# A change to a kernel

A Trainium2 kernel in raw Bass. Each change is traced through the code before it is run; then its result is given, and at the end why.

## The inputs

From the reference program:

~~~python
kernel_name = 'mk_adaln_d1_jaxref_r8_ff96c9'
~~~

The reference program's inputs, by name, type and shape:

~~~text
L0_attn_x: float32 [16, 256, 128]
L0_attn_w_q: float32 [128, 128]
L0_attn_w_k: float32 [128, 128]
L0_attn_w_v: float32 [128, 128]
L0_attn_w_o: float32 [128, 128]
L0_ffn_k0: bool [256, 512]
L0_ffn_k1: bool [512, 512]
L0_ffn_k2: bool [512, 128]
L0_ffn_s0: float32 []
L0_ffn_s1: float32 []
L0_ffn_s2: float32 []
L0_c: float32 [16, 128]
L0_wmod: float32 [128, 768]
~~~

## The kernel

This version passes the check below. Parts that the changes do not touch are left out, as marked.

~~~python
import concourse.bass as bass
from concourse import mybir
from contextlib import ExitStack
import numpy as np
BATCHES, SEQ, EMB, HEADS = 16, 256, 128, 16
HEAD_DIM = EMB // HEADS
HIDDEN = 512
LANES = 128
TILES = SEQ // LANES
PARTS = 3
PRODUCTS = [(0, 0), (0, 1), (0, 2), (1, 0), (1, 1), (2, 0)]
STACK = len(PRODUCTS) * HEAD_DIM
SCORE_ROWS = STACK + PARTS
MCOLS = PARTS * HEADS
RING = 4
# ... lines 16 to 21 left out
class Batch:
    def __init__(self, turn, k):
        self.turn, self.k = turn, k
        self.slot, self.pair = k % RING, k % 2
        self.known = k if isinstance(turn, int) else None
    def plus(self, d):
        return Batch(self.turn, self.k + d)
    def exists(self):
        return self.known is None or 0 <= self.known < BATCHES
    def number(self):
        return self.turn * RING + self.k
    def count(self, each, extra):
        return self.turn * (RING * each) + (self.k * each + extra)
    def in_slot(self, each):
        return self.turn * each + (self.k // RING + 1) * each
    def capped(self, ahead):
        n = self.count(1, ahead)
        return min(n, BATCHES) if isinstance(n, int) else n
def wait(engine, sem, value):
    if not isinstance(value, int) or value > 0:
        engine.wait_ge(sem, value)
def adaln_block(nc: bass.Bass, x, wq, wk, wv, wo, rope, eye, c_t, wmod, k0, k1, k2, scales, out):
# ... lines 44 to 48 left out
    with ctx:
        def sb(name, shape, dt=f32):
            return ctx.enter_context(nc.sbuf_tensor(name, shape, dt))
        def ps(name, shape):
            return ctx.enter_context(nc.psum_tensor(name, shape, f32))
        def sem(name):
            return ctx.enter_context(nc.semaphore(name))
        X = sb("X", [LANES, BATCHES, TILES, EMB])
        WQ = sb("WQ", [EMB, 2, EMB])
        WK = sb("WK", [EMB, 2, EMB])
        WV = sb("WV", [EMB, EMB])
        WO = sb("WO", [EMB, EMB])
        ROPE = sb("ROPE", [LANES, 2, 2 * SEQ])
        EYE = sb("EYE", [LANES, LANES])
        EYEB = sb("EYEB", [LANES, LANES], bf16)
        CT = sb("CT", [EMB, BATCHES])
        SILU = sb("SILU", [EMB, 3, BATCHES])
        WMOD = sb("WMOD", [EMB, 6 * EMB])
        MOD = sb("MOD", [EMB, 6, BATCHES])
        GATE = sb("GATE", [EMB, 4, 2, BATCHES])
        SCALE = sb("SCALE", [LANES, 3])
# ... lines 70 to 72 left out
        BN = sb("BN", [LANES, TILES, 6])
        MEANVAR = sb("MEANVAR", [LANES, 2, TILES, 2])
        CONST = sb("CONST", [LANES, 3, GROUP])
        LN = sb("LN", [LANES, 4, TILES])
        XH = sb("XH", [LANES, TILES, EMB])
        HT = sb("HT", [EMB, SEQ])
# ... lines 79 to 85 stand in the diff
        NREST = sb("NREST", [LANES, TILES, 2, HEADS // 2])
        NPART = sb("NPART", [LANES, TILES, LANES], bf16)
        MROW = sb("MROW", [MCOLS, SEQ], bf16)
        PT = sb("PT", [LANES, 2 * QUAD, TILES, SEQ])
        OTS = sb("OTS", [LANES, HEADS // QUAD, SEQ])
        RDEN = sb("RDEN", [LANES, TILES, HEADS])
        YN = sb("YN", [LANES, TILES, EMB])
        YT = sb("YT", [EMB, SEQ])
        OE = sb("OE", [EMB, SEQ])
        U0 = sb("U0", [EMB, 2, HIDDEN], u8)
        U1 = sb("U1", [LANES, BLOCKS, HIDDEN], u8)
        U2 = sb("U2", [LANES, BLOCKS, EMB], u8)
        W0 = sb("W0", [EMB, HIDDEN], f32r)
        W1 = sb("W1", [LANES, BLOCKS, HIDDEN], f32r)
        W2 = sb("W2", [LANES, BLOCKS, EMB], f32r)
# ... lines 101 to 103 left out
        FXH = sb("FXH", [LANES, GROUP, EMB])
        FH = sb("FH", [EMB, 2, SEQ])
        WDIFF = sb("WDIFF", [EMB, HIDDEN])
        FHHI = sb("FHHI", [EMB, 2 * SEQ], f32r)
        FHLO = sb("FHLO", [EMB, 2 * SEQ], f32r)
        HI = [sb(f"HI{n}", [LANES, BLOCKS, GROUP * LANES], f32r) for n in range(2)]
        LO = [sb(f"LO{n}", [LANES, BLOCKS, GROUP * LANES], f32r) for n in range(2)]
        FY = sb("FY", [EMB, 2, SEQ])
        OUT = sb("OUT", [LANES, GROUP, EMB])
        S1 = [ps(f"S1{n}", [LANES, TILES, SEQ]) for n in range(3)]
        S2 = [ps(f"S2{n}", [LANES, TILES, SEQ]) for n in range(2)]
        OT = ps("OT", [LANES, 2, SEQ])
        PA = ps("PA", [LANES, 2 * SEQ])
# ... lines 117 to 127 stand in the diff
        q_ready, k_ready, v_ready, v_copied = sem("q_ready"), sem("k_ready"), sem("v_ready"), sem("v_copied")
        turned_q, turned_k, sum_ready = sem("turned_q"), sem("turned_k"), sem("sum_ready")
        part1, rest_ready, part2, part3 = sem("part1"), sem("rest_ready"), sem("part2"), sem("part3")
        stack_ready = [sem(f"stack_ready{n}") for n in range(RING)]
        mrows_ready = [sem(f"mrows_ready{n}") for n in range(RING)]
        s1_ready, max_ready, mpart_step, mparts_ready = sem("s1_ready"), sem("max_ready"), sem("mpart_step"), sem("mparts_ready")
        mT_ready, mT_copied = sem("mT_ready"), sem("mT_copied")
        s2_ready, exp_ready, pv_ready, ot_copied = sem("s2_ready"), sem("exp_ready"), sem("pv_ready"), sem("ot_copied")
        y_turned, rden_ready, y_normed = sem("y_turned"), sem("rden_ready"), sem("y_normed")
        yT_ready, yT_copied, o_ready, o_gated = sem("yT_ready"), sem("yT_copied"), sem("o_ready"), sem("o_gated")
        o_turned, x1_ready = sem("o_turned"), sem("x1_ready")
        fw_ready = sem("fw_ready")
        f_bn, f_stats, f_ln_step, f_ln = sem("f_bn"), sem("f_stats"), sem("f_ln_step"), sem("f_ln")
        f_xhat, f_xT, f_hT, f_hhi, f_hlo = sem("f_xhat"), sem("f_xT"), sem("f_hT"), sem("f_hhi"), sem("f_hlo")
        sign_step, wdiff_ready = sem("sign_step"), sem("wdiff_ready")
        block_ready, hi_ready, lo_ready = sem("block_ready"), sem("hi_ready"), sem("lo_ready")
# ... lines 144 to 157 stand in the diff
            return FBANKS[f][:, :, :].rearrange("p a t -> p (a t)")
# ... lines 159 to 185 stand in the diff
                wait(sp, mT_copied, b.count(1, 1))
                for half in range(2):
                    row, n = 64 * half + STACK, PARTS * HEADS // 2
                    sp.dma_start(ST[b.slot][row:row + PARTS, :, 0, :],
                                 MROW[half * n:(half + 1) * n, :]).then_inc(mrows_ready[b.slot], 16)
            def whole_stack(b):
                for last, parts in enumerate((part1, part2, part3)):
                    stack(b, parts, last)
            def iteration(b):
                if b.plus(1).exists():
                    max_rows(b.plus(1))
                if b.plus(3).exists():
                    whole_stack(b.plus(3))
# ... lines 199 to 203 left out
            with sp.Fori(0, 3) as turn:
                for j in range(RING):
                    iteration(Batch(turn, 1 + j))
            for b in range(13, BATCHES):
                iteration(Batch(0, b))
            for g in range(GROUPS):
                sp.wait_ge(out_ready, g + 1)
                sp.dma_start(out_v[:, 2 * g:2 * g + 2, :, :], OUT[:, :, :]).then_inc(out_stored, 16)
            sp.wait_ge(out_stored, 16 * GROUPS)
        @block.gpsimd
# ... lines 214 to 222 stand in the diff
                wait(pool, stats_ready, b.count(1, 1))
                wait(pool, xhat_ready, b.count(1, 0))
                mv = MEANVAR[:, b.pair]
                pool.tensor_tensor(LN[:, 0, :], mv[:, :, 1], CONST[:, 1, 0:TILES], ALU.add).then_inc(ln_step, 1)
                wait(pool, ln_step, b.count(3, 1))
                pool.tensor_tensor(LN[:, 1, :], LN[:, 0, :], CONST[:, 0, 0:TILES], ALU.pow).then_inc(ln_step, 1)
                wait(pool, ln_step, b.count(3, 2))
                pool.tensor_tensor(LN[:, 2, :], mv[:, :, 0], LN[:, 1, :], ALU.mult).then_inc(ln_step, 1)
                wait(pool, ln_step, b.count(3, 3))
                pool.tensor_tensor(LN[:, 3, :], LN[:, 2, :], CONST[:, 2, 0:TILES], ALU.mult).then_inc(ln_ready, 1)
            def rotate_and_split(b):
                wait(pool, turned_k, b.count(1, 1))
# ... lines 235 to 263 stand in the diff
                    iteration(Batch(turn, 1 + j))
            pool.wait_ge(ffn_loaded, 48)
            pool.wait_ge(sign_step, 5)
            pool.tensor_scalar(W1[:, :, :], U1[:, :, :], SIGN2[:, 0, 1:2], SIGN2[:, 1, 1:2],
                               ALU.mult, ALU.add).then_inc(fw_ready, 1)
            pool.tensor_scalar(W2[:, :, :], U2[:, :, :], 2.0, -1.0, ALU.mult, ALU.add).then_inc(fw_ready, 1)
            def f_norm(g):
# ... lines 271 to 273 left out
                pool.tensor_tensor(FLN[:, 0, :], FMV[:, :, 1], CONST[:, 1, :], ALU.add).then_inc(f_ln_step, 1)
# ... lines 275 to 280 left out
            def h_low(g):
                pool.wait_ge(f_hhi, g + 1)
                pool.tensor_tensor(FHLO[:, :], FH[:, :, :].rearrange("p a t -> p (a t)"),
                                   FHHI[:, :].bitcast(f32), ALU.subtract).then_inc(f_hlo, 1)
            for g in range(2):
                f_norm(g)
                h_low(g)
            with pool.Fori(2, GROUPS) as g:
                f_norm(g)
# ... lines 290 to 296 stand in the diff
                wait(act, xT_ready, b.count(1, 0))
                for t in range(TILES):
                    ins = act.activation(XH[:, t, :], X[:, at(b), t, :], ACT.Identity,
                                         bias=LN[:, 3, t:t + 1], scale=LN[:, 1, t:t + 1])
                ins.then_inc(xhat_ready, 1)
            def at(b):
                return b.known if b.known is not None else bass.ds(b.number(), 1)
            def col(tile, j, b):
                n = b.number() if b.known is None else b.known
                return tile[:, j, bass.ds(n, 1)] if b.known is None else tile[:, j, n:n + 1]
# ... lines 307 to 322 stand in the diff
                if h % QUAD == 0:
                    wait(act, pv_ready, b.count(4, h // QUAD - 1))
                act.activation(PT[:, h % (2 * QUAD), :, :], S2[h % 2][:, :, :], ACT.Exp).then_inc(exp_ready, 1)
            def copy_ot(b, half):
                wait(act, pv_ready, b.count(4, 2 * half + 2))
                wait(act, y_turned, b.count(2, 0))
                act.activation(OTS[:, 2 * half:2 * half + 2, :], OT[:, :, :],
                               ACT.Copy).then_inc(ot_copied, 1)
            def copy_yt(b):
                wait(act, yT_ready, b.count(1, 1))
                wait(act, o_ready, b.count(1, 0))
                act.activation(YT[:, :], PB[:, 0:SEQ], ACT.Copy).then_inc(yT_copied, 1)
            def copy_mt(b):
                wait(act, mT_ready, b.count(1, 1))
                if b.k > 0 or b.known is None:
                    before = b.plus(-1)
                    wait(act, mrows_ready[before.slot], before.in_slot(32))
                act.activation(MROW[:, :], MT_PSUM[0:MCOLS, :], ACT.Copy).then_inc(mT_copied, 1)
# ... lines 341 to 346 stand in the diff
                for h in range(HEADS):
                    if b.exists():
                        exps(b, h)
# ... lines 350 to 356 stand in the diff
                    if b.plus(2).exists() and h == 2:
                        copy_v(b.plus(2))
                    if prep.exists():
                        if h == 3:
                            normalise(prep)
                        if h == 5:
                            modulate(prep)
                    if b.exists() and h == 9:
                        copy_ot(b, 0)
                    if b.known == BATCHES - 1 and h == 6:
# ... lines 367 to 378 stand in the diff
            with act.Fori(0, 3) as turn:
                for j in range(RING):
                    iteration(Batch(turn, 1 + j))
            for b in range(13, BATCHES - 1):
                iteration(Batch(0, b))
            def f_mod(g):
# ... lines 385 to 387 left out
                for u in range(2):
                    n = g * 2 + u
                    c = slice(n, n + 1) if isinstance(g, int) else bass.ds(n, 1)
                    ins = act.activation(FH[:, u, :], PA[:, u * SEQ:(u + 1) * SEQ], ACT.Identity,
                                         bias=MOD[:, 3, c], scale=MOD[:, 4, c])
# ... lines 393 to 417 left out
            last = Batch(0, BATCHES - 1)
# ... lines 419 to 430 left out
            with act.Fori(1, GROUPS - 1) as g:
                f_group(g, True)
# ... lines 433 to 446 stand in the diff
                if b.known is not None and b.known < 4:
                    dve.wait_ge(x_loaded[x_chunk(b.known)], 16)
                wait(dve, stats_ready, b.count(1, 0))
                wait(dve, ln_ready, b.count(1, -1))
                for t in range(TILES):
                    dve.bn_stats(BN[:, t, :], X[:, at(b), t, :]).then_inc(bn_ready, 1)
            def aggregate(b):
# ... lines 454 to 474 stand in the diff
                dve.wait_ge(sign_step, 2)
                dve.tensor_tensor(SIZE[:, 0:2], SCALE[:, 0:2], SIGN[:, :], ALU.mult)
                dve.tensor_scalar(SIGN2[:, 0, :], SIGN[:, :], 2.0, None, ALU.mult)
                dve.tensor_scalar(SIGN2[:, 1, :], SIGN[:, :], -1.0, None, ALU.mult).then_inc(sign_step, 1)
                dve.wait_ge(sign_step, 3)
                dve.tensor_scalar(SIZE[:, 2:3], SIZE[:, 0:1], SIZE[:, 1:2], 8.0, ALU.mult, ALU.mult).then_inc(sign_step, 1)
                dve.wait_ge(sign_step, 4)
                dve.tensor_tensor(SIZE[:, 3:4], SIZE[:, 2:3], SCALE[:, 2:3], ALU.mult).then_inc(sign_step, 1)
                dve.wait_ge(sign_step, 5)
                dve.tensor_scalar(MOD[:, 5, :], MOD[:, 5, :], SIZE[:, 3:4], None, ALU.mult).then_inc(mod_step, 1)
# ... lines 485 to 490 stand in the diff
                dve.tensor_tensor(TURNED[:, 1, :], PA[:, :], ROPE[:, 1, :], ALU.mult).then_inc(turned_k, 1)
            def maximum(b, h):
                wait(dve, s1_ready, b.count(HEADS, h + 1))
                if h == 0:
                    wait(dve, mparts_ready, b.count(1, -1))
                dve.tensor_reduce(NMAX[:, b.pair, :, h % 2, h // 2], S1[s1_bank(h)][:, :, :], AX.X, ALU.max,
                                  negate=True).then_inc(max_ready, 1)
            def split_max(b):
                wait(dve, max_ready, b.count(HEADS, HEADS))
                wait(dve, mT_ready, b.count(1, 0))
                if b.known == 0:
                    dve.wait_ge(ones_set, 1)
                nm = NMAX[:, b.pair]
                part = NPART[:, :, 0:MCOLS].rearrange("p t (a c n) -> p t a c n", a=2, c=PARTS)
                dve.tensor_copy(part[:, :, :, 0, :], nm).then_inc(mpart_step, 1)
                wait(dve, mpart_step, b.count(3, 1))
                dve.tensor_tensor(NREST[:, :, :, :], nm, part[:, :, :, 0, :], ALU.subtract).then_inc(mpart_step, 1)
# ... lines 508 to 510 left out
                dve.tensor_tensor(part[:, :, :, 2, :], NREST[:, :, :, :], part[:, :, :, 1, :],
                                  ALU.subtract).then_inc(mparts_ready, 1)
            def normalise_y(b, t):
# ... lines 514 to 517 left out
                dve.reciprocal(RDEN[:, t, :], y[:, :, HEAD_DIM]).then_inc(rden_ready, 1)
                wait(dve, rden_ready, b.count(2, t + 1))
                dve.tensor_tensor(YN[:, t, :].rearrange("p (h d) -> p h d", d=HEAD_DIM), y[:, :, 0:HEAD_DIM],
                                  RDEN[:, t, :].unsqueeze(2).to_broadcast([LANES, HEADS, HEAD_DIM]),
                                  ALU.mult).then_inc(y_normed, 1)
            def add_attention(b):
                wait(dve, o_turned, b.count(1, 1))
                xs = X[:, at(b), :, :] if b.known is not None else X[:, at(b), :, :].rearrange("p o t e -> p (o t) e")
                dve.tensor_tensor(xs, PB[:, 0:SEQ].rearrange("p (t e) -> p t e", t=TILES), xs,
                                  ALU.add).then_inc(x1_ready, 1)
            def iteration(b):
                tail, prep = b.plus(-1), b.plus(3)
                if prep.exists():
                    statistics(prep)
                for h in range(HEADS):
                    m = b.plus(1 + h // LEAD)
                    if prep.exists() and h == 0:
                        wait(dve, bn_ready, prep.count(TILES, TILES))
                    if m.exists():
                        maximum(m, (h + LEAD) % HEADS)
                    if prep.exists() and h == 0:
                        aggregate(prep)
# ... lines 540 to 555 stand in the diff
                        f_aggregate(1)
                    if b.known == BATCHES - 1 and h == 7:
# ... lines 558 to 566 stand in the diff
            def f_statistics(g):
                if not isinstance(g, int) or g > 0:
# ... lines 569 to 576 left out
            def f_normalise(g):
# ... lines 578 to 580 left out
                for t in range(GROUP):
                    ins = dve.tensor_scalar(FXH[:, t:t + 1, :], XF[:, tile_at(g, t), :], FLN[:, 1, t:t + 1],
                                            FLN[:, 3, t:t + 1], ALU.mult, ALU.add)
# ... lines 584 to 587 left out
            def low(g, layer, kb):
                dve.wait_ge(hi_ready, g * 8 + (4 * layer + kb + 1))
                dve.scalar_tensor_tensor(LO[layer][:, kb, :], layer_bank(g, layer, kb), 0.0, HI[layer][:, kb, :].bitcast(f32),
                                         ALU.max, ALU.subtract).then_inc(lo_ready, 1)
            def f_output(g):
# ... lines 593 to 595 left out
                dve.tensor_tensor(OUT[:, :, :], OT[:, :, :].rearrange("p a (t e) -> p (a t) e", e=EMB),
                                  XF[:, tile_at(g, 0, GROUP), :], ALU.add).then_inc(out_ready, 1)
            def f_group(g, ahead):
# ... lines 599 to 610 left out
                    f_aggregate(g + 2)
                low(g, 1, 3)
# ... lines 613 to 637 stand in the diff
                for j in range(RING):
                    iteration(Batch(turn, 1 + j))
            for b in range(13, BATCHES - 1):
# ... lines 641 to 643 left out
            dve.tensor_tensor(WDIFF[:, :], U0[:, 0, :], U0[:, 1, :], ALU.subtract).then_inc(wdiff_ready, 1)
            dve.wait_ge(wdiff_ready, 1)
            dve.tensor_scalar(W0[:, :], WDIFF[:, :], SIGN[:, 0:1], None, ALU.mult).then_inc(fw_ready, 1)
            last = Batch(0, BATCHES - 1)
# ... lines 648 to 659 left out
            dve.wait_ge(x1_ready, BATCHES - 1)
# ... lines 661 to 669 left out
            dve.wait_ge(x1_ready, BATCHES)
            with dve.Fori(1, GROUPS - 2) as g:
                f_group(g, 2)
            f_group(GROUPS - 2, 1)
            f_group(GROUPS - 1, 0)
# ... lines 675 to 690 stand in the diff
            def project(b, w, ready, free, free_at):
                wait(pe, free, free_at)
                for s in range(2):
# ... lines 694 to 703 stand in the diff
                base, n = 64 * (h % 2), h // 2
                if h == 0:
                    wait(pe, stack_ready[b.slot], b.in_slot(16 * STACK_DMAS))
                wait(pe, max_ready, b.count(HEADS, s1_bank_read(h)))
                rows = ST[b.slot][base:base + STACK, n, :, :]
                for t in range(TILES):
                    ins = pe.matmul(S1[s1_bank(h)][:, t, :], rows[:, 0, t * LANES:(t + 1) * LANES], rows[:, 1, :],
                                    start=True, stop=True)
# ... lines 712 to 720 stand in the diff
                                       NPART[:, t, :], EYEB[:, :])
                ins.then_inc(mT_ready, 1)
            def shifted_scores(b, h):
# ... lines 724 to 726 left out
                wait(pe, exp_ready, b.count(HEADS, h - 1))
                rows = ST[b.slot][base:base + SCORE_ROWS, n, :, :]
                for t in range(TILES):
                    ins = pe.matmul(S2[h % 2][:, t, :], rows[:, 1, t * LANES:(t + 1) * LANES], rows[:, 0, :],
                                    start=True, stop=True)
                ins.then_inc(s2_ready, 1)
# ... lines 733 to 739 stand in the diff
                    ins = pe.matmul(OT[32 * c:32 * c + 32, quad % 2, :], VS[b.slot][:, t, h, :],
                                    PT[:, h % (2 * QUAD), t, :], start=(t == 0), stop=(t == TILES - 1))
                if t == TILES - 1:
                    ins.then_inc(pv_ready, 1)
            def turn_y(b, t):
# ... lines 745 to 747 left out
                else:
                    wait(pe, y_normed, b.count(2, 1))
                for q in range(HEADS // QUAD):
                    ins = pe.transpose(PB[:, q * LANES:(q + 1) * LANES], OTS[:, q, t * LANES:(t + 1) * LANES], EYE[:, :])
# ... lines 752 to 758 stand in the diff
            def project_out(b):
# ... lines 760 to 769 stand in the diff
            def iteration(b):
                tail, prep = b.plus(-1), b.plus(3)
                for h in range(HEADS):
                    if b.exists():
                        shifted_scores(b, h)
                    m = b.plus(1 + h // LEAD)
                    if m.exists():
                        scores_for_max(m, (h + LEAD) % HEADS)
                    if tail.exists():
                        if h in (0, 1):
# ... lines 780 to 788 stand in the diff
                        if h == 15:
                            turn_out(tail)
                    if b.exists() and h in (4, 5, 8, 9, 12, 14):
                        weigh_values(b, (h - 4) // QUAD, int(h not in (4, 8, 12)))
                    if b.plus(2).exists() and h == 2:
                        project_v(b.plus(2))
                    if prep.exists():
                        if h == 5:
                            turn_x(prep)
                        if h == 7:
# ... lines 799 to 805 stand in the diff
                            pe.wait_ge(v_copied, BATCHES)
                            pe.wait_ge(o_gated, BATCHES - 2)
                            f_turn(0)
                        if h == 8:
                            pe.wait_ge(max_ready, HEADS * BATCHES)
# ... lines 811 to 815 left out
            def f_turn(g):
# ... lines 817 to 819 left out
                for t in range(GROUP):
                    ins = pe.transpose(PA[:, t * LANES:(t + 1) * LANES], FXH[:, t, :], EYE[:, :])
# ... lines 822 to 845 left out
            def f_layer2(g):
                if not isinstance(g, int) or g > 0:
                    pe.wait_ge(y_gated, g)
                for kb in range(BLOCKS):
                    pe.wait_ge(lo_ready, g * 8 + (kb + 5))
                    pe.matmul(PB[:, :], W2[:, kb, :], HI[1][:, kb, :], start=(kb == 0), stop=False)
                    ins = pe.matmul(PB[:, :], W2[:, kb, :], LO[1][:, kb, :], start=False, stop=(kb == BLOCKS - 1))
                ins.then_inc(y_ready, 1)
            def f_turn_back(g):
# ... lines 855 to 857 left out
                for t in range(GROUP):
                    ins = pe.transpose(OT[:, t // 2, (t % 2) * LANES:(t % 2 + 1) * LANES],
                                       FY[:, t // 2, (t % 2) * LANES:(t % 2 + 1) * LANES], EYE[:, :])
                ins.then_inc(y_back, 1)
            def f_group(g, more):
# ... lines 863 to 867 left out
                f_layer1(g, 2)
                f_layer1(g, 3)
# ... lines 870 to 886 stand in the diff
            iteration(Batch(0, 0))
            with pe.Fori(0, 3) as turn:
                for j in range(RING):
                    iteration(Batch(turn, 1 + j))
            for b in range(13, BATCHES - 1):
                iteration(Batch(0, b))
            last = Batch(0, BATCHES - 1)
# ... lines 894 to 896 left out
            pe.wait_ge(exp_ready, HEADS * BATCHES)
            pe.wait_ge(o_gated, BATCHES - 1)
# ... lines 899 to 910 left out
            pe.wait_ge(x1_ready, BATCHES)
            f_layer2(0)
            pe.wait_ge(o_gated, BATCHES)
# ... lines 914 to 962 left out
~~~

## The check

Each version is built for the chip and then run in the instruction-level simulator with its race detector on. The run must end, and the outputs must be finite and agree with the reference within bounds. A version can fail by a data race, a semaphore race, a deadlock, NaN or inf, wrong values, a read of memory that it has not written, or a refusal by the build. The simulator fills memory that was never written with NaN and refuses most reads of bytes that still belong to an earlier tile.

## Change 1, to the kernel above

~~~diff
--- before.py
+++ after.py
@@ -79,7 +79,7 @@
         TURNED = sb("TURNED", [LANES, 2, 2 * SEQ])
         QK = sb("QK", [LANES, 2, SEQ])
         REST = sb("REST", [LANES, 2, SEQ])
-        QKP = sb("QKP", [LANES, 2, PARTS, SEQ], bf16)
+        QKP = [sb(f"QKP{n}", [LANES, 2, PARTS, SEQ], bf16) for n in range(2)]
         ST = [sb(f"ST{r}", [LANES, HEADS // 2, 2, SEQ], bf16) for r in range(RING)]
         VS = [sb(f"VS{r}", [LANES, TILES, HEADS, 32]) for r in range(RING)]
         NMAX = sb("NMAX", [LANES, 2, TILES, 2, HEADS // 2])
@@ -117,11 +117,12 @@
         PB = ps("PB", [LANES, 2 * SEQ])
         MT_PSUM = PB[:, 0:SEQ // 2].bitcast(bf16)
         FBANKS = S1 + S2
-        x_loaded = [sem(f"x_loaded{n}") for n in range(4)]
-        w_loaded = sem("w_loaded")
+        x_loaded = [sem(f"x_loaded{n}") for n in range(5)]
+        eye_loaded, wqk_loaded, wv_loaded, wo_loaded = sem("eye_loaded"), sem("wqk_loaded"), sem("wv_loaded"), sem("wo_loaded")
+        gates_loaded = sem("gates_loaded")
         mod_loaded = sem("mod_loaded")
         ffn_loaded = sem("ffn_loaded")
-        ones_set, eyeb_set = sem("ones_set"), sem("eyeb_set")
+        ones_set, row_ones_set, eyeb_set = sem("ones_set"), sem("row_ones_set"), sem("eyeb_set")
         c_exp, silu_step, mod_ready, mod_step = sem("c_exp"), sem("silu_step"), sem("mod_ready"), sem("mod_step")
         bn_ready, stats_ready, ln_step, ln_ready = sem("bn_ready"), sem("stats_ready"), sem("ln_step"), sem("ln_ready")
         xhat_ready, xT_ready, hT_ready = sem("xhat_ready"), sem("xT_ready"), sem("hT_ready")
@@ -144,14 +145,14 @@
         y_ready, y_gated, y_back, out_ready, out_stored = (sem("y_ready"), sem("y_gated"), sem("y_back"),
                                                            sem("out_ready"), sem("out_stored"))
         STACK_DMAS = 2 * len(PRODUCTS)
-        X_CHUNKS = [0, 1, 4, 8, 16]
+        X_CHUNKS = [0, 1, 2, 4, 8, 16]
         def s1_bank(h):
             return 1 if h == HEADS - 1 else h % 3
         def s1_bank_read(h):
             before = [g for g in range(h - HEADS, h) if s1_bank(g % HEADS) == s1_bank(h)]
             return before[-1] + 1
         def x_chunk(b):
-            return max(n for n in range(4) if X_CHUNKS[n] <= b)
+            return max(n for n in range(5) if X_CHUNKS[n] <= b)
         def layer_bank(g, layer, f):
             if layer == 0:
                 f = (1, 2, 0, 1)[f] if isinstance(g, int) and g == 0 else (4, 0, 1, 2)[f]
@@ -159,27 +160,32 @@
         block = ctx.enter_context(nc.Block())
         @block.sync
         def _(sp):
-            for n in range(4):
+            def load_x(n):
                 sp.dma_start(X[:, X_CHUNKS[n]:X_CHUNKS[n + 1]], x_v[:, X_CHUNKS[n]:X_CHUNKS[n + 1]]).then_inc(x_loaded[n], 16)
-                if n == 0:
-                    sp.dma_start(CT[:, :], c_t).then_inc(mod_loaded, 16)
-                    sp.dma_start(WMOD[:, :], wmod).then_inc(mod_loaded, 16)
-                    sp.dma_start(SCALE[:, :], scales.to_broadcast([LANES, 3])).then_inc(mod_loaded, 16)
-                    sp.dma_start(EYE[:, :], eye).then_inc(w_loaded, 16)
-                    for dst, src in ((WQ, wq), (WK, wk), (ROPE, rope)):
-                        sp.dma_start(dst[:, :, :], src).then_inc(w_loaded, 16)
-                    for dst, src in ((WV, wv), (WO, wo)):
-                        sp.dma_start(dst[:, :], src).then_inc(w_loaded, 16)
+            load_x(0)
+            sp.dma_start(CT[:, :], c_t).then_inc(mod_loaded, 16)
+            sp.dma_start(WMOD[:, 0:2 * EMB], wmod[:, 0:2 * EMB]).then_inc(mod_loaded, 16)
+            sp.dma_start(EYE[:, :], eye).then_inc(eye_loaded, 16)
+            for dst, src in ((WQ, wq), (WK, wk), (ROPE, rope)):
+                sp.dma_start(dst[:, :, :], src).then_inc(wqk_loaded, 16)
+            load_x(1)
+            sp.dma_start(WV[:, :], wv).then_inc(wv_loaded, 16)
+            sp.dma_start(WMOD[:, 2 * EMB:6 * EMB], wmod[:, 2 * EMB:6 * EMB]).then_inc(gates_loaded, 16)
+            sp.dma_start(SCALE[:, :], scales.to_broadcast([LANES, 3])).then_inc(gates_loaded, 16)
+            load_x(2)
+            sp.dma_start(WO[:, :], wo).then_inc(wo_loaded, 16)
+            load_x(3)
+            load_x(4)
             sp.dma_start(U0[:, :, :], k0.rearrange("(s p) n -> p s n", s=2)).then_inc(ffn_loaded, 16)
             sp.dma_start(U1[:, :, :], k1.rearrange("(s p) n -> p s n", s=BLOCKS)).then_inc(ffn_loaded, 16)
             sp.dma_start(U2[:, :, :], k2.rearrange("(s p) n -> p s n", s=BLOCKS)).then_inc(ffn_loaded, 16)
             def stack(b, parts, last):
                 wait(sp, parts, b.count(1, 1))
                 if b.known is not None and b.known < RING and last == 0:
-                    sp.wait_ge(ones_set, b.known + 1)
+                    sp.wait_ge(row_ones_set, b.known + 1)
                 for j, (qp, kp) in enumerate(PRODUCTS):
                     for half in range(2 if max(qp, kp) == last else 0):
-                        row, src = 64 * half + HEAD_DIM * j, QKP[64 * half:64 * half + 64, :, :, :]
+                        row, src = 64 * half + HEAD_DIM * j, QKP[b.pair][64 * half:64 * half + 64, :, :, :]
                         src = src.rearrange("p a c t -> p (a c) t")[:, qp:PARTS + kp + 1:PARTS + kp - qp, :]
                         sp.dma_start(ST[b.slot][row:row + HEAD_DIM, :, :, :], src).then_inc(stack_ready[b.slot], 16)
             def max_rows(b):
@@ -214,9 +220,7 @@
         def _(pool):
             for n, value in enumerate((-0.5, EPS, -1.0)):
                 pool.memset(CONST[:, n, :], value)
-            pool.memset(NPART[:, :, :], 0.0)
             def constants(r):
-                pool.memset(ST[r][:, :, 1, :], 1.0)
                 pool.memset(VS[r][:, :, :, HEAD_DIM + 1:32], 0.0)
                 pool.memset(VS[r][:, :, :, HEAD_DIM:HEAD_DIM + 1], 1.0).then_inc(ones_set, 1)
             def layer_norm(b):
@@ -235,29 +239,45 @@
                 wait(pool, part3, b.count(1, 0))
                 pool.tensor_tensor(QK[:, :, :], TURNED[:, :, 0:SEQ], TURNED[:, :, SEQ:2 * SEQ],
                                    ALU.add).then_inc(sum_ready, 1)
-                if b.k > 0 or b.known is None:
-                    before = b.plus(-1)
+                first_part(b)
+                wait(pool, sum_ready, b.count(1, 1))
+                wait(pool, part1, b.count(1, 1))
+                second_part(b)
+                pool.tensor_tensor(REST[:, :, :], QK[:, :, :], QKP[b.pair][:, :, 0, :], ALU.subtract).then_inc(rest_ready, 1)
+                wait(pool, rest_ready, b.count(1, 1))
+                wait(pool, part2, b.count(1, 1))
+                pool.tensor_tensor(QKP[b.pair][:, :, 2, :], REST[:, :, :], QKP[b.pair][:, :, 1, :],
+                                   ALU.subtract).then_inc(part3, 1)
+            def first_part(b):
+                if b.k > 1 or b.known is None:
+                    before = b.plus(-2)
                     wait(pool, stack_ready[before.slot], before.in_slot(16 * STACK_DMAS))
                 wait(pool, s2_ready, b.count(HEADS, -(RING - 1) * HEADS))
-                pool.tensor_tensor(QKP[:, :, 0, :], TURNED[:, :, 0:SEQ], TURNED[:, :, SEQ:2 * SEQ],
+                pool.tensor_tensor(QKP[b.pair][:, :, 0, :], TURNED[:, :, 0:SEQ], TURNED[:, :, SEQ:2 * SEQ],
                                    ALU.add).then_inc(part1, 1)
-                wait(pool, sum_ready, b.count(1, 1))
-                wait(pool, part1, b.count(1, 1))
-                pool.tensor_tensor(QKP[:, :, 1, :], QK[:, :, :], QKP[:, :, 0, :], ALU.subtract).then_inc(part2, 1)
-                pool.tensor_tensor(REST[:, :, :], QK[:, :, :], QKP[:, :, 0, :], ALU.subtract).then_inc(rest_ready, 1)
-                wait(pool, rest_ready, b.count(1, 1))
-                wait(pool, part2, b.count(1, 1))
-                pool.tensor_tensor(QKP[:, :, 2, :], REST[:, :, :], QKP[:, :, 1, :], ALU.subtract).then_inc(part3, 1)
+            def second_part(b):
+                pool.tensor_tensor(QKP[b.pair][:, :, 1, :], QK[:, :, :], QKP[b.pair][:, :, 0, :],
+                                   ALU.subtract).then_inc(part2, 1)
             def iteration(b):
                 if b.plus(3).exists():
                     layer_norm(b.plus(3))
                     rotate_and_split(b.plus(3))
+            pool.memset(NPART[:, :, :], 0.0)
             constants(0)
             pool.wait_ge(ones_set, 1)
-            for n in range(3):
+            for n in range(2):
                 layer_norm(Batch(0, n))
                 constants(n + 1)
-                rotate_and_split(Batch(0, n))
+            constants(3)
+            for n in range(2):
+                pool.wait_ge(turned_k, n + 1)
+                first_part(Batch(0, n))
+                if n == 0:
+                    layer_norm(Batch(0, 2))
+                pool.wait_ge(sum_ready, n + 1)
+                pool.wait_ge(part1, n + 1)
+                second_part(Batch(0, n))
+            rotate_and_split(Batch(0, 2))
             iteration(Batch(0, 0))
             with pool.Fori(0, 3) as turn:
                 for j in range(RING):
@@ -290,7 +310,7 @@
                 h_low(g)
         @block.scalar
         def _(act):
-            act.wait_ge(mod_loaded, 48)
+            act.wait_ge(mod_loaded, 32)
             act.activation(SILU[:, 0, :], CT[:, :], ACT.Exp, scale=-1.0).then_inc(c_exp, 1)
             def normalise(b):
                 wait(act, ln_ready, b.count(1, 1))
@@ -307,16 +327,17 @@
             def modulate(b):
                 wait(act, xT_ready, b.count(1, 1))
                 if b.known == 0:
-                    act.wait_ge(mod_step, 6)
+                    act.wait_ge(mod_step, 2)
                 act.activation(HT[:, :], PA[:, 0:SEQ], ACT.Identity, bias=col(MOD, 0, b),
                                scale=col(MOD, 1, b)).then_inc(hT_ready, 1)
             def copy_v(b):
                 wait(act, v_ready, b.count(1, 1))
+                bank = OT[:, :, :].rearrange("p a t -> p (a t)") if b.known in (0, 1) else PA
                 wait(act, pv_ready, b.count(4, -4 * (RING - 1)))
                 if b.known is not None and b.known < RING:
                     act.wait_ge(ones_set, b.known + 1)
                 act.activation(VS[b.slot][:, :, :, 0:HEAD_DIM],
-                               PA[:, 0:SEQ].rearrange("p (t h d) -> p t h d", t=TILES, h=HEADS),
+                               bank[:, 0:SEQ].rearrange("p (t h d) -> p t h d", t=TILES, h=HEADS),
                                ACT.Copy).then_inc(v_copied, 1)
             def exps(b, h):
                 wait(act, s2_ready, b.count(HEADS, h + 1))
@@ -341,6 +362,8 @@
             def gate(b):
                 wait(act, o_ready, b.count(1, 1))
                 wait(act, o_turned, b.count(1, 0))
+                if b.known == 0:
+                    act.wait_ge(mod_step, 8)
                 act.activation(OE[:, :], PA[:, 0:SEQ], ACT.Identity, scale=col(MOD, 2, b)).then_inc(o_gated, 1)
             def iteration(b):
                 tail, prep = b.plus(-1), b.plus(3)
@@ -350,7 +373,7 @@
                     if tail.exists():
                         if h == 1:
                             copy_ot(tail, 1)
-                        if h == 11:
+                        if h == 8:
                             copy_yt(tail)
                         if h == 13:
                             gate(tail)
@@ -367,12 +390,13 @@
                         f_mod(0)
                     if b.known == BATCHES - 1 and h in (9, 10, 12, 14):
                         f_relu(0, 0, (9, 10, 12, 14).index(h))
-                    if b.plus(1).exists() and h == 9:
+                    if b.plus(1).exists() and h == 11:
                         copy_mt(b.plus(1))
+            normalise(Batch(0, 0))
             for n in range(3):
-                normalise(Batch(0, n))
                 modulate(Batch(0, n))
                 if n < 2:
+                    normalise(Batch(0, n + 1))
                     copy_v(Batch(0, n))
             copy_mt(Batch(0, 0))
             iteration(Batch(0, 0))
@@ -433,14 +457,14 @@
             f_group(GROUPS - 1, False)
         @block.vector
         def _(dve):
+            for r in range(RING - 1):
+                dve.memset(ST[r][:, :, 1, :], 1.0).then_inc(row_ones_set, 1)
             dve.wait_ge(c_exp, 1)
             dve.tensor_scalar(SILU[:, 1, :], SILU[:, 0, :], 1.0, None, ALU.add).then_inc(silu_step, 1)
             dve.wait_ge(silu_step, 1)
             dve.reciprocal(SILU[:, 2, :], SILU[:, 1, :]).then_inc(silu_step, 1)
             dve.wait_ge(silu_step, 2)
             dve.tensor_tensor(SILU[:, 0, :], SILU[:, 2, :], CT[:, :], ALU.mult).then_inc(silu_step, 1)
-            dve.wait_ge(w_loaded, 96)
-            dve.tensor_copy(EYEB[:, :], EYE[:, :]).then_inc(eyeb_set, 1)
             def at(b):
                 return b.known if b.known is not None else bass.ds(b.number(), 1)
             def statistics(b):
@@ -454,21 +478,25 @@
                 for t in range(TILES):
                     ins = dve.bn_aggr(MEANVAR[:, b.pair, t, :], BN[:, t, :])
                 ins.then_inc(stats_ready, 1)
+            def modulation_first():
+                dve.wait_ge(mod_ready, 1)
+                dve.tensor_copy(MOD[:, 0, :], PB[:, 0:BATCHES]).then_inc(mod_step, 1)
+                dve.tensor_scalar(MOD[:, 1, :], PB[:, BATCHES:2 * BATCHES], 1.0, None, ALU.add).then_inc(mod_step, 1)
             def modulation():
-                dve.wait_ge(mod_ready, 1)
-                dve.tensor_copy(MOD[:, :, :], PB[:, 0:6 * BATCHES].rearrange("p (j b) -> p j b", j=6)).then_inc(mod_step, 1)
-                dve.wait_ge(mod_step, 1)
-                dve.tensor_scalar(MOD[:, 1:5:3, :], MOD[:, 1:5:3, :], 1.0, None, ALU.add)
+                dve.wait_ge(mod_ready, 2)
+                dve.tensor_copy(MOD[:, 2:6, :], PB[:, 2 * BATCHES:6 * BATCHES].rearrange("p (j b) -> p j b", j=4)).then_inc(mod_step, 1)
+                dve.wait_ge(mod_step, 3)
+                dve.tensor_scalar(MOD[:, 4, :], MOD[:, 4, :], 1.0, None, ALU.add)
                 dve.tensor_scalar(GATE[:, 0], MOD[:, 2:6:3, :], -1.0, None, ALU.mult)
                 dve.tensor_scalar(GATE[:, 1], MOD[:, 2:6:3, :], 0.0, 2.0, ALU.is_ge, ALU.mult).then_inc(mod_step, 1)
-                dve.wait_ge(mod_step, 2)
+                dve.wait_ge(mod_step, 4)
                 dve.tensor_tensor(GATE[:, 2], MOD[:, 2:6:3, :], GATE[:, 0], ALU.max).then_inc(mod_step, 1)
-                dve.wait_ge(mod_step, 3)
+                dve.wait_ge(mod_step, 5)
                 dve.tensor_scalar(GATE[:, 3], GATE[:, 2], 0.25, None, ALU.max)
                 dve.tensor_scalar(GATE[:, 0], GATE[:, 1], -1.0, None, ALU.add).then_inc(mod_step, 1)
-                dve.wait_ge(mod_step, 4)
+                dve.wait_ge(mod_step, 6)
                 dve.tensor_tensor(MOD[:, 2:6:3, :], GATE[:, 0], GATE[:, 3], ALU.mult).then_inc(mod_step, 1)
-                dve.wait_ge(mod_step, 5)
+                dve.wait_ge(mod_step, 7)
                 dve.tensor_scalar(SIGN[:, :], SCALE[:, 0:2], 0.0, 2.0, ALU.is_ge, ALU.mult).then_inc(sign_step, 1)
                 dve.wait_ge(sign_step, 1)
                 dve.tensor_scalar(SIGN[:, :], SIGN[:, :], -1.0, None, ALU.add).then_inc(sign_step, 1)
@@ -485,6 +513,8 @@
             def turn_q(b):
                 wait(dve, q_ready, b.count(1, 1))
                 wait(dve, part1, b.count(1, 0))
+                if b.known in (1, 2):
+                    dve.wait_ge(sum_ready, b.known)
                 dve.tensor_tensor(TURNED[:, 0, :], PA[:, :], ROPE[:, 0, :], ALU.mult).then_inc(turned_q, 1)
             def turn_k(b):
                 wait(dve, k_ready, b.count(1, 1))
@@ -540,16 +570,16 @@
                     if tail.exists():
                         if h == 3:
                             normalise_y(tail, 0)
-                        if h == 6:
+                        if h == 5:
                             normalise_y(tail, 1)
                         if h == 15:
                             add_attention(tail)
                     if prep.exists():
                         if h == 7:
                             turn_q(prep)
-                        if h == 10:
+                        if h == 11:
                             turn_k(prep)
-                    if b.plus(1).exists() and h == 8:
+                    if b.plus(1).exists() and h == 9:
                         split_max(b.plus(1))
                     if b.known == BATCHES - 1 and h == 5:
                         dve.wait_ge(f_bn, 2)
@@ -558,9 +588,6 @@
                         h_high(0)
                     if b.known == BATCHES - 1 and h in (9, 10, 12, 14):
                         low(0, 0, (9, 10, 12, 14).index(h))
-            def prepare(b):
-                turn_q(b)
-                turn_k(b)
             def tile_at(g, t, n=1):
                 return slice(g * GROUP + t, g * GROUP + t + n) if isinstance(g, int) else bass.ds(g * GROUP + t, n)
             XF = X[:, :, :, :].rearrange("p b t e -> p (b t) e")
@@ -613,25 +640,53 @@
                 if ahead > 0:
                     for kb in range(BLOCKS):
                         low(g + 1, 0, kb)
-            statistics(Batch(0, 0))
-            dve.wait_ge(bn_ready, TILES * 1)
-            aggregate(Batch(0, 0))
+            def sum_parts(b):
+                wait(dve, turned_k, b.count(1, 1))
+                wait(dve, part2, b.count(1, 0))
+                dve.tensor_tensor(QK[:, :, :], TURNED[:, :, 0:SEQ], TURNED[:, :, SEQ:2 * SEQ],
+                                  ALU.add).then_inc(sum_ready, 1)
+            def rest_part(b):
+                wait(dve, sum_ready, b.count(1, 1))
+                wait(dve, part1, b.count(1, 1))
+                wait(dve, part3, b.count(1, 0))
+                dve.tensor_tensor(REST[:, :, :], QK[:, :, :], QKP[b.pair][:, :, 0, :], ALU.subtract).then_inc(rest_ready, 1)
+            def third_part(b):
+                wait(dve, rest_ready, b.count(1, 1))
+                wait(dve, part2, b.count(1, 1))
+                dve.tensor_tensor(QKP[b.pair][:, :, 2, :], REST[:, :, :], QKP[b.pair][:, :, 1, :],
+                                  ALU.subtract).then_inc(part3, 1)
+            def measure(b):
+                statistics(b)
+                dve.wait_ge(bn_ready, TILES * (b.known + 1))
+                aggregate(b)
+            first, second, third = (Batch(0, n) for n in range(3))
+            measure(first)
+            modulation_first()
+            dve.wait_ge(wqk_loaded, 48)
+            measure(second)
+            turn_q(first)
+            turn_k(first)
+            sum_parts(first)
+            turn_q(second)
+            rest_part(first)
+            third_part(first)
+            turn_k(second)
+            sum_parts(second)
+            measure(third)
+            turn_q(third)
+            rest_part(second)
+            third_part(second)
+            turn_k(third)
             modulation()
-            statistics(Batch(0, 1))
-            dve.wait_ge(bn_ready, TILES * 2)
-            aggregate(Batch(0, 1))
-            prepare(Batch(0, 0))
-            statistics(Batch(0, 2))
-            dve.wait_ge(bn_ready, TILES * 3)
-            aggregate(Batch(0, 2))
-            prepare(Batch(0, 1))
+            dve.wait_ge(eye_loaded, 16)
+            dve.tensor_copy(EYEB[:, :], EYE[:, :]).then_inc(eyeb_set, 1)
+            dve.memset(ST[RING - 1][:, :, 1, :], 1.0).then_inc(row_ones_set, 1)
             for h in range(HEADS):
                 maximum(Batch(0, 0), h)
             split_max(Batch(0, 0))
-            prepare(Batch(0, 2))
             for h in range(LEAD):
                 maximum(Batch(0, 1), h)
-            for n in range(4):
+            for n in range(5):
                 dve.wait_ge(x_loaded[n], 16)
             iteration(Batch(0, 0))
             with dve.Fori(0, 3) as turn:
@@ -675,16 +730,21 @@
             f_output(GROUPS - 1)
         @block.tensor
         def _(pe):
-            pe.wait_ge(mod_loaded, 48)
+            def modulation(js):
+                for j in js:
+                    ins = pe.matmul(PB[:, j * BATCHES:(j + 1) * BATCHES], WMOD[:, j * EMB:(j + 1) * EMB],
+                                    SILU[:, 0, :], start=True, stop=True)
+                ins.then_inc(mod_ready, 1)
+            pe.wait_ge(mod_loaded, 32)
             pe.wait_ge(silu_step, 3)
-            for j in range(6):
-                ins = pe.matmul(PB[:, j * BATCHES:(j + 1) * BATCHES], WMOD[:, j * EMB:(j + 1) * EMB],
-                                SILU[:, 0, :], start=True, stop=True)
-            ins.then_inc(mod_ready, 1)
-            pe.wait_ge(w_loaded, 96)
+            modulation((0, 1))
+            pe.wait_ge(eye_loaded, 16)
             def turn_x(b):
                 wait(pe, xhat_ready, b.count(1, 1))
-                wait(pe, v_copied, b.count(1, 0))
+                if b.known in (0, 1, 2):
+                    wait(pe, turned_k, b.known)
+                else:
+                    wait(pe, v_copied, b.count(1, 0))
                 for t in range(TILES):
                     ins = pe.transpose(PA[:, t * LANES:(t + 1) * LANES], XH[:, t, :], EYE[:, :])
                 ins.then_inc(xT_ready, 1)
@@ -694,10 +754,15 @@
                     ins = pe.matmul(PA[:, s * SEQ:(s + 1) * SEQ], w[:, s, :], HT[:, :], start=True, stop=True)
                 ins.then_inc(ready, 1)
             def project_v(b):
-                wait(pe, turned_k, b.count(1, 1))
-                wait(pe, o_gated, b.count(1, -3))
+                if b.known in (0, 1):
+                    bank = OT[:, :, :].rearrange("p a t -> p (a t)")
+                    wait(pe, v_copied, b.known)
+                else:
+                    bank = PA
+                    wait(pe, turned_k, b.count(1, 1))
+                    wait(pe, o_gated, b.count(1, -3))
                 for t in range(TILES):
-                    ins = pe.matmul(PA[:, t * LANES:(t + 1) * LANES], HT[:, t * LANES:(t + 1) * LANES],
+                    ins = pe.matmul(bank[:, t * LANES:(t + 1) * LANES], HT[:, t * LANES:(t + 1) * LANES],
                                     WV[:, :], start=True, stop=True)
                 ins.then_inc(v_ready, 1)
             def scores_for_max(b, h):
@@ -712,9 +777,9 @@
                 ins.then_inc(s1_ready, 1)
             def turn_max(b):
                 wait(pe, mparts_ready, b.count(1, 1))
-                wait(pe, y_normed, b.count(2, -2))
+                wait(pe, yT_copied, b.count(1, -1))
                 if b.known == 0:
-                    pe.wait_ge(mod_step, 1)
+                    pe.wait_ge(mod_step, 3)
                     pe.wait_ge(eyeb_set, 1)
                 for t in range(TILES):
                     ins = pe.transpose(MT_PSUM[:, t * LANES:(t + 1) * LANES],
@@ -733,7 +798,7 @@
             def weigh_values(b, quad, t):
                 if t == 0:
                     wait(pe, exp_ready, b.count(HEADS, QUAD * quad + QUAD))
-                    wait(pe, v_copied, b.count(1, 1))
+                    wait(pe, v_copied, 2 if b.known == 0 else b.count(1, 1))
                     wait(pe, ot_copied, b.count(2, quad // 2))
                 for c in range(QUAD):
                     h = QUAD * quad + c
@@ -752,7 +817,6 @@
                 ins.then_inc(y_turned, 1)
             def turn_y_back(b):
                 wait(pe, y_normed, b.count(2, 2))
-                wait(pe, mT_copied, b.capped(3))
                 for t in range(TILES):
                     ins = pe.transpose(PB[:, t * LANES:(t + 1) * LANES], YN[:, t, :], EYE[:, :])
                 ins.then_inc(yT_ready, 1)
@@ -760,10 +824,12 @@
                 wait(pe, yT_copied, b.count(1, 1))
                 wait(pe, v_copied, b.capped(4))
                 wait(pe, turned_k, b.capped(5))
+                if b.known == 0:
+                    pe.wait_ge(wo_loaded, 16)
                 pe.matmul(PA[:, 0:SEQ], WO[:, :], YT[:, :], start=True, stop=True).then_inc(o_ready, 1)
             def turn_out(b):
                 wait(pe, o_gated, b.count(1, 1))
-                wait(pe, yT_copied, b.count(1, 1))
+                wait(pe, mT_copied, b.capped(3))
                 for t in range(TILES):
                     ins = pe.transpose(PB[:, t * LANES:(t + 1) * LANES], OE[:, t * LANES:(t + 1) * LANES], EYE[:, :])
                 ins.then_inc(o_turned, 1)
@@ -780,9 +846,9 @@
                             weigh_values(tail, 3, h)
                         if h == 3:
                             turn_y(tail, 0)
-                        if h == 6:
+                        if h == 5:
                             turn_y(tail, 1)
-                        if h == 11:
+                        if h == 8:
                             turn_y_back(tail)
                         if h == 13:
                             project_out(tail)
@@ -799,7 +865,7 @@
                             project(prep, WQ, q_ready, hT_ready, prep.count(1, 1))
                         if h == 10:
                             project(prep, WK, k_ready, turned_q, prep.count(1, 1))
-                    if b.plus(1).exists() and h == 9:
+                    if b.plus(1).exists() and h == 11:
                         turn_max(b.plus(1))
                     if b.known == BATCHES - 1:
                         if h == 4:
@@ -870,17 +936,21 @@
                 if more:
                     f_layer0(g + 1)
                 f_layer2(g)
-            def prepare(b):
+            for b in (Batch(0, n) for n in range(3)):
                 turn_x(b)
+                if b.known == 0:
+                    pe.wait_ge(wqk_loaded, 48)
                 project(b, WQ, q_ready, hT_ready, b.count(1, 1))
                 project(b, WK, k_ready, turned_q, b.count(1, 1))
-            prepare(Batch(0, 0))
-            project_v(Batch(0, 0))
-            prepare(Batch(0, 1))
-            project_v(Batch(0, 1))
+                if b.known == 0:
+                    pe.wait_ge(wv_loaded, 16)
+                if b.known < 2:
+                    project_v(b)
+                if b.known == 0:
+                    pe.wait_ge(gates_loaded, 32)
+                    modulation((2, 3, 4, 5))
             for h in range(HEADS):
                 scores_for_max(Batch(0, 0), h)
-            prepare(Batch(0, 2))
             turn_max(Batch(0, 0))
             for h in range(LEAD):
                 scores_for_max(Batch(0, 1), h)
~~~

### Trace

1. The diff in order.
 - QKP becomes two bf16 tensors chosen by `b.pair`.
 - Load semaphores are split (`eye_loaded`, `wqk_loaded`, `wv_loaded`, `wo_loaded`, `gates_loaded`, five `x_loaded`), and `row_ones_set` is new.
 - SP: loads reordered, WMOD in two pieces, `stack` waits on `row_ones_set`.
 - Pool: the ST memset goes, `first_part` and `second_part` are split out, and the prologue has `layer_norm(Batch(0, 2))` inside a new loop.
 - Act: `mod_step` waits 2 and 8, `copy_v` reads OT for batches 0 and 1, `copy_yt` at h 8, `copy_mt` at h 11, prologue reordered.
 - DVE: ST memsets, split modulation, QK/REST/QKP work for batches 0 and 1, moved slots, new prologue.
 - PE: modulation in two parts on PB, `project_v` on OT, changed waits in `turn_x`, `turn_max`, `turn_y_back`, `turn_out`, new prologue order.

2. QKP space. Each copy is 2·3·256·2 = 3072 bytes per partition, so growth is 3 KiB. The large printed tensors (X 16 KiB, four ST 32 KiB, four VS 16 KiB, PT 16 KiB, HI and LO 32 KiB, the rest about 70 KiB) come to roughly 182 KB, against the 208 KiB that the Trainium skill's SBUF page gives as usable. There is ample room. The new semaphores leave the printed list below the 256 on the core, of which some are reserved.

3. Loads. Does each first reader have its bytes? SILU needs CT: `mod_loaded` reaches 32 from CT and WMOD columns 0:256, and Act and PE wait for 32. `modulation((0, 1))` reads columns 0:256 only. Later columns and SCALE follow `gates_loaded` 32 on PE, and DVE reaches SCALE after `mod_ready` 2. WQ, WK and ROPE have `wqk_loaded` 48 on PE and DVE. WV has `wv_loaded` 16 and WO has `wo_loaded` 16. All are the complete totals of their semaphores.

4. PB during modulation. Could PE write columns 32:96 while DVE reads 0:32? The second part comes after `project` of batch 0, which needs `hT_ready` 1; Act gives that only after `mod_step` 2, which DVE reaches with both PB reads. Ordered. The counts run 1, 2 (first), 3 (copy), 4, 5, 6, 7, 8, and the waits 3 to 7 in `modulation` match them; `gate` takes 8.

5. OT as the V bank. `project_v` of batch 0 waits `v_copied` 0 and of batch 1 waits 1. The first `weigh_values` waits `v_copied` 2, so both Act reads precede the first PV write. Closed.

6. PA and HT in the prologue. `turn_x` of batch 1 waits `turned_k` 1, which follows DVE's last read of PA. HT is rewritten by `modulate(1)` after `copy_v(0)` on Act, which waited `v_ready` 1, the end of all reads of HT for batch 0. XH is rewritten under `xT_ready` 1. No overlap here.

7. TURNED, QK and REST. `turn_q(second)` waits `part1` 1 and `sum_ready` 1, so both readers of TURNED part 0 are done. This section makes DVE and Pool depend on each other in both directions, so their orders need running by hand.

8. DVE order: `measure(first)` (stats_ready 1), `modulation_first`, `measure(second)` (stats_ready 2), `turn_q(first)`, `turn_k(first)` (turned_k 1), `sum_parts(first)` (sum_ready 1), `turn_q(second)`, `rest_part(first)` (rest_ready 1), `third_part(first)`, `turn_k(second)`, `sum_parts(second)`, `measure(third)` (stats_ready 3).

9. Pool order: NPART memset, `constants(0)`, `layer_norm(Batch(0, 0))`, `constants(1)`, `layer_norm(Batch(0, 1))`, `constants(2)`, `constants(3)`. The second loop with n = 0 then runs `pool.wait_ge(turned_k, 1)`, `first_part(Batch(0, 0))` (part1 1), `layer_norm(Batch(0, 2))`, the waits on `sum_ready` and `part1`, and `second_part(Batch(0, 0))` (part2 1).

10. What does `layer_norm(Batch(0, 2))` need? Its first line is `wait(pool, stats_ready, b.count(1, 1))`. With turn 0 and k 2, `count` gives 0 + (2·1 + 1) = 3. `stats_ready` is incremented once per `aggregate`, so the third increment comes from `measure(third)`. `xhat_ready` 2 is not the obstacle: `ln_ready` 2 exists, and `normalise(1)` needs `xT_ready` 1, which exists.

11. Can DVE reach `measure(third)` by then? `rest_part(first)` has `sum_ready` 1, `part1` 1 and `part3` 0, and passes. `third_part(first)` executes `wait(dve, part2, b.count(1, 1))`, that is part2 ≥ 1. The only increment of `part2` is in `second_part`, on Pool, behind `layer_norm(Batch(0, 2))`. DVE therefore stops at part2 = 0 with `stats_ready` = 2, and Pool stops at stats_ready ≥ 3.

12. Could another path break the cycle? Both engines run in program order: the Trainium skill's TensorE page calls the DVE queue strict FIFO, and a sequencer stopped at a wait issues nothing later. `aggregate` has no earlier third call, since `iteration(Batch(0, 0))` is far later. The other users of `part2` only wait: SP's `stack`, Pool's `rotate_and_split`, DVE's `sum_parts`. All numbers are Python ints here, so timing plays no part. The cycle is closed.

13. Remaining places. `turn_y_back` loses `mT_copied`, but `copy_yt` moves to h 8 before `turn_max` at 11, which waits `yT_copied`; `turn_out` takes the `mT_copied` wait. QKP reuse waits for the stack DMAs of two batches earlier. ST row memsets on DVE precede the SP writes through `row_ones_set` 1 to 4. None of these is reached in steady state if step 11 holds, and the accesses before the stop are ordered by steps 3 to 7.

14. Forecast. The build has no evident objection and the earlier accesses are ordered. The stop is met in the prologue on every schedule: Pool waits for `stats_ready` 3 while DVE waits for `part2` 1. The run should end as a deadlock.

Verdict before the run: it deadlocks (chance of passing: 2 in 100).

### Result

The version deadlocked.

~~~text
DeadlockException: Deadlock detected!
simulate(): machine quiescent with 7 timeline(s) still parked — deadlock:
  Core 0: PL waits for DVE, DVE waits for PL.
  The program has branches, so an instruction said to be still to come may never run.
  Core 0: PL is stuck at I-291 (EventSemaphore, just before kernel.py:230): stats_ready (Sem120) is 2 and must be >= 3. DVE I-1536 (BNStatsAggregate, kernel.py:479) would add 1, but comes 8 instructions after I-1523, where DVE is stuck; 5 more instructions would add to it.
  Core 0: DVE is stuck at I-1523 (TensorTensor, kernel.py:656): part2 (Sem135) is 0 and must be >= 1. PL I-301 (TensorTensor, kernel.py:259) would add 1, but comes 6 instructions after I-291, where PL is stuck; 7 more instructions would add to it.
  Core 0: SP is stuck at I-75 (DMACopy, kernel.py:190): part2 (Sem135) is 0 and must be >= 1. PL I-301 (TensorTensor, kernel.py:259) would add 1, but comes 6 instructions after I-291, where PL is stuck; 7 more instructions would add to it.
  Core 0: ACT is stuck at I-562 (EventSemaphore, just before kernel.py:319): ln_ready (Sem122) is 2 and must be >= 3. PL I-298 (TensorTensor, kernel.py:236) would add 1, but comes 4 instructions after I-291, where PL is stuck; 5 more instructions would add to it.
  Core 0: PE is stuck at I-2649 (EventSemaphore, just before kernel.py:749): xhat_ready (Sem123) is 2 and must be >= 3. ACT I-564 (Activation, kernel.py:319) would add 1, but comes 2 instructions after I-562, where ACT is stuck; 5 more instructions would add to it.
~~~

## Trying a fix

Steps 9 to 11 found this fault. PL I-291 waits for stats_ready 3 in `layer_norm(Batch(0, 2))`, while DVE I-1523 waits in `third_part(first)` for part2 1, which PL I-301 adds only afterwards. Pool must issue `second_part(Batch(0, 0))` first.

~~~diff
--- before.py
+++ after.py
@@ -273,9 +273,9 @@
                 pool.wait_ge(turned_k, n + 1)
                 first_part(Batch(0, n))
-                if n == 0:
-                    layer_norm(Batch(0, 2))
                 pool.wait_ge(sum_ready, n + 1)
                 pool.wait_ge(part1, n + 1)
                 second_part(Batch(0, n))
+                if n == 0:
+                    layer_norm(Batch(0, 2))
             rotate_and_split(Batch(0, 2))
             iteration(Batch(0, 0))
~~~

Pool now adds part2 1 after only turned_k 1, sum_ready 1 and part1 1. DVE then passes `third_part(first)`, and `measure(third)` supplies stats_ready 3 before `turn_q(third)` needs part1 2. Act's `modulate(Batch(0, 1))` precedes its wait for ln_ready 3, so k_ready 2 can arrive. No count changes. The risk is a later fault in the moved steady-state PB work, never reached so far; the printed waits there appear to match. Chance of passing: 88 in 100.

The patched version passed the check.

The run confirms that issuing `second_part(Batch(0, 0))` before `layer_norm(Batch(0, 2))` ends the deadlock. It also carries the moved steady-state work through to correct outputs in the simulator; the patched version was not run on a chip. The patch cures the fault with no added wait. It gives up only the place of `layer_norm(Batch(0, 2))` between `first_part` and `second_part`, and the printed prologue shows no other place to mend.

## Why change 1 failed

A wait cannot be met if its increment stands, in program order, behind another wait whose own increment the waiting engine issues only after the first wait. The rule comes from the code and the message. Before the change, Pool formed all three parts itself, and DVE waited for none of `part2`. A chip would hang too: the numbers are fixed, the engines issue in order, and the Trainium skill's page on debugging hangs lists unsatisfiable semaphore waits as a cause.

The trace in hindsight. The forecast of the trace was right, and by the true cause. Steps 8 to 12 decided it, and they hold. Step 12 leaves unsaid that `rotate_and_split` also raises `part2`, through its call of `second_part`; on Pool its first call comes after `layer_norm(Batch(0, 2))` too, so the cycle stays closed. The space sum in step 2 rests on `GROUP`, `BLOCKS` and `QUAD`, whose definitions are left out; the build did produce a program, which settles that doubt. The failing run did not get past the prologue, so it left parts of steps 3 to 5 and most of step 13 untested. The patched version keeps those lines and passed with the race detector on.

To carry over. When prologue work is split between two engines that signal each other, write out both program orders and check for each wait that its increment does not stand behind a wait for something the first engine issues only later.
